# A change to a kernel

A Trainium2 kernel in raw Bass. Each change is traced through the code before it is run; then its result is given, and at the end why.

## The kernel

This version passes the check below. Parts that the changes do not touch are left out, as marked.

~~~python
import concourse.bass as bass
from concourse import mybir
from contextlib import ExitStack
def graph_transformer_layer(
    nc: bass.Bass,
    x: bass.AP,
    src: bass.AP,
    dst: bass.AP,
    edge_type: bass.AP,
    node_type: bass.AP,
    comp_k: bass.AP,
    basis_k: bass.AP,
# ... lines 13 to 24 left out
):
    f32, i32, bf16 = mybir.dt.float32, mybir.dt.int32, mybir.dt.bfloat16
    ALU, ACT, AX = mybir.AluOpType, mybir.ActivationFunctionType, mybir.AxisListType
    P = 128
    N, D = x.shape
    E = src.shape[0]
    T, H, DK, _ = rel_att.shape
    NB = comp_k.shape[1]
# ... lines 33 to 35 left out
    BLOCKS = -(-N // P)
    NP = BLOCKS * P
    CB = 7
    CHUNKS = BLOCKS // CB
    CN = CB * P
    HALF = CN // 2
    assert CHUNKS * CB == BLOCKS and CN % 2 == 0 and HALF <= 512
    G = 32
    NBATCH = G // 4
# ... lines 45 to 48 left out
    TILES = TROWS * TPR
# ... lines 50 to 52 left out
    assert -(-E // P) <= TILES and TILES + BLOCKS - 1 <= P * TPR
    GROUPS = -(-(TILES + BLOCKS - 1) // G)
    IPR = 7
    ITEMS = P * IPR
    assert GROUPS * G <= ITEMS and GROUPS % 2 == 0
    W = D + H
# ... lines 59 to 62 left out
    WORK = 4 * P + 2 * 4 * P + 2 * 4 * D + WR * 4 * W + 2 * IH * P + 3 * IH * P
# ... lines 64 to 70 left out
    with ctx:
        def sb(name, shape, dt=f32):
            return ctx.enter_context(nc.sbuf_tensor(name, shape, dt))
        def pb(name):
            return ctx.enter_context(nc.psum_tensor(name, [P, 512], f32))
        def sem(name):
            return ctx.enter_context(nc.semaphore(name))
        ident = sb("ident", [P, P])
        ones = sb("ones", [1, P])
        lane = sb("lane", [P, P])
        item_no = sb("item_no", [P, IPR])
        type_no = sb("type_no", [96, 1])
        Ba = sb("Ba", [P, NB, D])
        Wl = sb("Wl", [P, D])
# ... lines 85 to 91 stand in the diff
        rows_idx = sb("rows_idx", [P, ITEMS], i32)
        iblk = sb("iblk", [1, ITEMS], i32)
        carries = sb("carries", [1, ITEMS])
        carry = sb("carry", [1, 3 * ITEMS], bf16)
        car = carry[:, :].rearrange("p (k i) -> p k i", k=3)
        kv = sb("kv", [P, 2 * G * 2 * D])
        onehot = sb("onehot", [P, 2 * G * P])
        work = sb("work", [P, WORK])
        seg = sb("seg", [P, 2 * (IH * P + 1)])
        rows8 = sb("rows8", [1, 3 * H * G])
        end_run = sb("end_run", [1, 2 * H * G + 2])
        end_out = sb("end_out", [1, 2 * H * G])
        run_top = sb("run_top", [1, 4 * H])
        cols = sb("cols", [P, 4])
        rise = sb("rise", [P, H])
        idx_now = [sb(f"idx_now{r}", [P, G], i32) for r in range(2)]
# ... lines 108 to 118 left out
        wv = s2.take(WR * 4 * W).rearrange("p (r u w) -> p r u w", r=WR, u=4)
# ... lines 120 to 124 left out
        x_in = [s1.take(CN) for _ in range(2)]
        xT = s1.take(CN)
# ... lines 127 to 129 left out
        w1 = Space(work, WORK)
        ntype = [w1.take(CN, 96).bitcast(i32) for _ in range(2)]
        is_type = [w1.take(CN // 2, 96).bitcast(bf16) for _ in range(2)]
        Bkv = w1.take(NB * 2 * D).rearrange("p (b k d) -> p b k d", b=NB, k=2)
        pri = w1.take(T)
        comp = w1.take(4 * NB, 96)
        comp_r = w1.take(4 * NB, 96)
        comp_p = w1.take(3 * 2 * NB, 96).bitcast(bf16).rearrange("p (k j) -> p k j", k=3)
        comp_s = w1.take(2 * NB, 96).bitcast(bf16)
        bias_in = w1.take(D, 96)
        bias_p = w1.take(3 * D // 2, 96).bitcast(bf16).rearrange("p (k d) -> p k d", k=3)
# ... lines 141 to 143 left out
        coef_kv = h1.take(BLOCKS * 2 * NB)
# ... lines 145 to 171 left out
        x3 = [s3.take(CN) for _ in range(2)]
        xT3 = [s3.take(CN) for _ in range(2)]
        y = [s3.take(CN) for _ in range(2)]
        yo = s3.take(CN)
# ... lines 176 to 178 left out
        stats = s3.take(CB * 6).rearrange("p (c k) -> p c k", c=CB)
        mv = s3.take(CB * 2).rearrange("p (c k) -> p c k", c=CB)
        rstd = s3.take(CB)
        shift = s3.take(CB)
        eps = s3.take(1)
        h3 = Space(onehot, 2 * G * P)
        anb = [h3.take(NB * CN).rearrange("p (b n) -> p b n", b=NB) for _ in range(2)]
        PB = [pb(f"pb{i}") for i in range(8)]
# ... lines 187 to 233 left out
        s_gathered = [[sem(f"s_gathered{r}_{b}") for b in range(NBATCH)] for r in range(2)]
# ... lines 235 to 238 left out
        s_edge_queries = sem("s_edge_queries")
# ... lines 240 to 246 left out
        s_carry_terms = sem("s_carry_terms")
        s_maxima = sem("s_maxima")
        s_weights = sem("s_weights")
        s_rise = sem("s_rise")
        s_rescaled = sem("s_rescaled")
        s_weighted = sem("s_weighted")
# ... lines 253 to 258 stand in the diff
        s_xT3_copied = sem("s_xT3_copied")
        s_products_turned = sem("s_products_turned")
        s_products_copied = sem("s_products_copied")
        s_block_multiplied = sem("s_block_multiplied")
        s_layer_out = sem("s_layer_out")
        s_residual = sem("s_residual")
        s_stats = sem("s_stats")
        s_mean_var = sem("s_mean_var")
        s_deviation = sem("s_deviation")
        s_inverse_deviation = sem("s_inverse_deviation")
        s_shift = sem("s_shift")
        s_normalised = sem("s_normalised")
        s_stored = sem("s_stored")
        block = ctx.enter_context(nc.Block())
        TERMS = 2 * NB
        XU = ((0, 4), (4, CB))
        def slot_uses(slot):
            return len(range(slot, BLOCKS, SLOTS))
        def copied(n):
            return n * RG + (RG if n < BLOCKS - 1 else 2)
# ... lines 279 to 282 left out
        TILES_AT, STARTS_AT, BIAS_AT, QUERIES_AT = 4, 8, 24, BLOCKS - 4
        COLUMNS_AT = [12, 13, 15, 16, 18, 19, 20]
        ITEMS_AT = [34, 35, 37, 38]
        ITEM_TURNS = [(0, 0, 4), (0, 4, IPR), (1, 0, 4), (1, 4, IPR)]
        MX_SCAN, MX_CARRY, MX_TOP, MX_DIFF, MX = 2, 12, 17, 18, 20
        V3 = 3
        XAT = 3
        SUMS = [[12, 13], [14, 15]] + [[2 * k, 2 * k + 1] for k in range(6)]
        ADDS = [[11, 12], [13, 14, 15], [0]] + [[2 * k - 1, 2 * k] for k in range(1, 6)]
# ... lines 292 to 298 stand in the diff
        QBANK = [4, 5, 6, 7, 0, 1, 3]
        QGROUPS = [(0, 2), (2, 4), (4, CB)]
        mark = {}
        def weights_of(b):
            return PB[1][:, b % 2 * 4 * H:(b % 2 + 1) * 4 * H].rearrange("p (u h) -> p u h", u=4)
        def known(g):
            return isinstance(g, int)
        def after(engine, s, base, per, k):
            if known(base) and base * per + k <= 0:
                return
            engine.wait_ge(s, base * per + k)
        def hold(engine):
            engine.wait_ge(s_const, 8)
        def hold_apart(engine):
            engine.sem_inc(s_hold, 1)
        @block.vector
        def _(dve):
# ... lines 316 to 333 left out
            did(v.tensor_tensor(comp_r, comp, comp_p[:, 0, :], ALU.subtract))
            did(v.tensor_copy(comp_p[:, 1, :], comp_r))
            did(v.tensor_tensor(comp_r, comp_r, comp_p[:, 1, :], ALU.subtract))
# ... lines 337 to 344 left out
            def terms(n):
# ... lines 346 to 348 left out
                for b in range(NB):
                    if b % 2 == 0:
                        dve.wait_ge(s_projected, n * 2 + b // 2 + 1)
                    for kind in range(2):
# ... lines 353 to 355 left out
                        if b == 0:
                            v.tensor_scalar(o, of, c, None, ALU.mult).then_inc(s_terms, 1)
                        else:
                            dve.wait_ge(s_terms, n * TERMS + 2 * (b - 1) + kind + 1)
                            v.scalar_tensor_tensor(o, of, c, o, ALU.mult, ALU.add).then_inc(s_terms, 1)
# ... lines 361 to 377 left out
            def starts():
                dve.wait_ge(s_tile_blocks_in, 16)
                tn = tfl[:, TILES:2 * TILES]
                v.tensor_tensor_scan(tcmp, tn, tn, 0.0, ALU.add, ALU.max).then_inc(s_scan, 1)
            def item_column(k):
                dve.wait_ge(s_pair_made, k + 1)
                v.tensor_reduce(fc[:, 0:2, k], pairs[k % 2].rearrange("p (a t) -> p a t", a=2), AX.X,
                                ALU.add).then_inc(s_column, 1)
# ... lines 386 to 402 left out
                    did(v.tensor_copy(bias3[32 * k:32 * k + 32, :], bias_p[32 * k:32 * k + 32, k, :]), "bias")
# ... lines 404 to 442 left out
            last = BLOCKS - 1
            for g in range(2, RG):
                dve.wait_ge(s_table_product, last * RG + g + 1)
                after(dve, s_table_stored[last % SLOTS], last // SLOTS, 16, 0)
                v.tensor_copy(stage_of(last, g), bank_of(g)).then_inc(s_table_split, 1)
            def combine(ch):
                for c0, c1 in QGROUPS:
                    for b in range(1, NB):
                        for c in range(c0, c1):
                            if b == 1:
                                dve.wait_ge(s_q_first, ch * CB + c + 1)
                            else:
                                dve.wait_ge(s_q_terms, (ch * CB + c0) * (NB - 1) + (b - 2) * (c1 - c0) + c - c0 + 1)
                            o = q_all[:, bass.ds((ch * CB + c) * D, D)]
                            v.scalar_tensor_tensor(o, PB[QBANK[c]][:, b * D:(b + 1) * D],
                                                   coef_q[:, bass.ds((ch * CB + c) * NB + b, 1)], o,
                                                   ALU.mult, ALU.add).then_inc(s_q_terms, 1)
# ... lines 460 to 465 left out
            def products(g, par, use, b):
                dve.wait_ge(s_gathered[par][b], use * 64 + 64)
                dve.wait_ge(s_edge_queries, g * NBATCH + b + 1)
# ... lines 469 to 471 left out
            def scores(g, par, b):
                dve.wait_ge(s_products, g * NBATCH + b + 1)
# ... lines 474 to 476 left out
                v.tensor_reduce(sc[:, :, l0:l0 + 4].rearrange("p h l -> p l h"),
                                prod[:, b % 2, :, :].rearrange("p u (h k) -> p u h k", h=H),
                                AX.X, ALU.add).then_inc(s_scores, 1)
# ... lines 480 to 487 left out
            def maxima(g, par, use):
# ... lines 489 to 505 left out
                def carried():
# ... lines 507 to 515 left out
                    step(v.tensor_tensor_scan(ahead, rows8[:, 0:HG], PB[7][0:1, 0:HG], 0.0,
                                              ALU.add, ALU.max))
                    step(v.tensor_tensor_scan(behind[:, ::-1], rows8[:, 3 * HG - 1:2 * HG - 1:-1],
                                              PB[7][0:1, 2 * HG - 1:HG - 1:-1], 0.0, ALU.add, ALU.max))
                    ready()
                    into = rows8[:, HG:2 * HG]
                    step(v.tensor_tensor(eout[:, 0, :, :, :], by_row(end_run[:, 0:HG]), by_row(into), ALU.add))
                    step(v.tensor_tensor(eout[:, 1, :, :, :], by_row(end_run[:, HG + 2:2 * HG + 2]),
                                         by_row(rows8[:, HG + 1:2 * HG + 1]), ALU.add))
                    ready()
                    step(v.tensor_tensor(eout[:, 0, 0, :, 0], run_in, r8[:, 1, :, 0], ALU.add))
                    step(v.memset(eout[:, 1, IH - 1, :, IL - 1:IL], -BIG))
                    assert k[0] == MX_CARRY
                def tops():
# ... lines 530 to 536 left out
                    step(v.tensor_tensor_scan(fwd, sg[:, 0:L], eT, 0.0, ALU.add, ALU.max))
                    ready()
                    step(v.tensor_tensor_scan(bwd[:, ::-1], sg[:, L:0:-1], fwd[:, ::-1], 0.0,
                                              ALU.add, ALU.max))
                    assert k[0] == MX_TOP
                def differences():
                    dve.wait_ge(s_tops_turned, g + 1)
                    step(v.tensor_tensor(diff, score[:, par, :], topT, ALU.subtract))
                    assert k[0] == MX_DIFF
                    step(v.tensor_tensor(delta, run_in, topT[0:1, 0:H * IL:IL], ALU.subtract))
                    ready()
                    v.tensor_copy(run_out, ahead[:, G - 1::G])
                    step(v.tensor_scalar(delta, delta, carries[0:1, bass.ds(g * G, 1)], None, ALU.mult))
                    assert k[0] == MX
                return scans, carried, tops, differences
            def weigh(g, par, b):
                dve.wait_ge(s_weights, g * NBATCH + wave_of[b][1] + 1)
                rows = rows_of(par, b)[:, :, D:2 * D]
                w = wv[:, b % WR, :, :]
                v.tensor_tensor(w[:, :, 0:D].rearrange("p u (h k) -> p u h k", h=H),
                                rows.rearrange("p u (h k) -> p u h k", h=H),
                                weights_of(b).unsqueeze(3).broadcast_to([P, 4, H, DK]), ALU.mult)\
                    .then_inc(s_weighted, 1)
            def blocks_of(g, i, count):
                return nc.values_load_multi_w_load_instructions(
                    iblk[0:1, bass.ds(g * G + i, count)], engines=(dve.engine,), min_val=0,
                    max_val=BLOCKS - 1, skip_runtime_bounds_check_because="clamped when written")[1]
            def rescale(g):
                (blk,) = blocks_of(g, 0, 1)
                a = agg[:, bass.ds(blk * W, W)]
                dve.wait_ge(s_rise, g + 1)
                after(dve, s_added, g, G, 0)
                v.tensor_tensor(a[:, 0:D].rearrange("p (h k) -> p h k", h=H),
                                a[:, 0:D].rearrange("p (h k) -> p h k", h=H),
                                rise[:, :].unsqueeze(2).broadcast_to([P, H, DK]), ALU.mult)\
# ... lines 572 to 578 stand in the diff
                blks = blocks_of(g, first, len(halves) * 2)
# ... lines 580 to 587 stand in the diff
            def merge(a, b):
                for k in range(max(len(a), len(b))):
                    for steps in (a, b):
                        if k < len(steps):
                            steps[k]()
            def group(g, par, use, prev):
                p, gp = 1 - par, g - 1
                scans, carried, tops, differences = maxima(gp, p, use if par else use - 1) if prev else [lambda: 0] * 4
                for s in range(NBATCH):
# ... lines 597 to 600 left out
                    elif s == 0:
                        late = adding(g - 2, ADDS[0]) if prev == 2 else [lambda: 0] * 4
# ... lines 603 to 610 left out
                    elif s == 1:
                        mine()
                        late = adding(g - 2, ADDS[1]) if prev == 2 else [lambda: 0] * 6
# ... lines 614 to 622 left out
                    else:
                        extra = [lambda b=b: weigh(gp, p, b) for b in WEIGHS[s]]
                        adds = adding(gp, ADDS[s])
                        if s == 2:
# ... lines 627 to 630 left out
                            merge(adds, [my_scores])
                        else:
                            merge(adds, [mine] + extra + [my_scores])
            dve.wait_ge(s_stage0, STAGE0)
            group(0, 0, 0, 0)
            group(1, 1, 0, 1)
            with dve.Fori(1, GROUPS // 2) as it:
                group(it * 2, 0, it, 2)
                group(it * 2 + 1, 1, it, 2)
# ... lines 640 to 655 stand in the diff
                ins.then_inc(s, 1)
# ... lines 657 to 662 stand in the diff
                chained(v.tensor_tensor(factor[par], rden.unsqueeze(1).broadcast_to([P, NB, CB, H]),
# ... lines 664 to 670 stand in the diff
                                             factor[par][:, b, c0:c1].unsqueeze(3).broadcast_to([P, c1 - c0, H, DK]),
                                             ALU.mult)
                    pr.then_inc(s_products_made, 1)
            def residual(ch, par):
                after(dve, s_normalised, ch - 1, CB, 0)
                for h, (c0, c1) in enumerate(((0, 4), (4, CB))):
                    dve.wait_ge(s_layer_out, ch * 2 + h + 1)
                    v.scalar_tensor_tensor(y[par][:, c0 * D:c1 * D], PB[4 + 2 * par + h][:, 0:(c1 - c0) * D],
                                           0.0, x3[par][:, c0 * D:c1 * D], ALU.max, ALU.add)\
                        .then_inc(s_residual, 1)
                    dve.wait_ge(s_residual, ch * 2 + h + 1)
                    for c in range(c0, c1):
                        v.bn_stats(stats[:, c, :], y[par][:, c * D:(c + 1) * D]).then_inc(s_stats, 1)
                dve.wait_ge(s_stats, ch * CB + CB)
                after(dve, s_normalised, ch, CB, 0)
# ... lines 686 to 705 stand in the diff
            products3(0, 0)
            stage3(0, 0, first=True)
            stage3(1, 1)
# ... lines 709 to 716 stand in the diff
                after(sp, s_x_turned, ch - 1, 2, 0)
                rest = N - (CHUNKS - 1) * CN - (CB - 1) * P if ch == CHUNKS - 1 else P
                xi = x_in[ch % 2].rearrange("p (c d) -> p c d", c=CB)
                sp.dma_start(xi[:, 0:CB - 1, :],
                             x[ch * CN:ch * CN + (CB - 1) * P, :].rearrange("(c p) d -> p c d", p=P))\
                    .then_inc(s_x_loaded[ch % 2], 16)
                sp.dma_start(xi[0:rest, CB - 1, :], x[ch * CN + (CB - 1) * P:ch * CN + (CB - 1) * P + rest, :])\
                    .then_inc(s_x_loaded[ch % 2], 16)
            def types_chunk(ch):
# ... lines 726 to 728 left out
                many = N - (CHUNKS - 1) * CN if ch == CHUNKS - 1 else CN
                for k in range(3):
                    sp.dma_start(ntype[ch % 2][32 * k:32 * k + T, 0:many],
                                 node_type[ch * CN:ch * CN + many].rearrange("(a n) -> a n", a=1)
# ... lines 733 to 739 left out
            for kind, w in enumerate((basis_k, basis_v)):
# ... lines 741 to 749 left out
            def x_again(ch, par):
                after(sp, s_x_again_turned, ch - 1, CB, 0)
                hold(sp)
                rest = N - (CHUNKS - 1) * CN - (CB - 1) * P if known(ch) and ch == CHUNKS - 1 else P
                xi = x_q[par].rearrange("p (c d) -> p c d", c=CB)
                sp.dma_start(xi[:, 0:CB - 1, :],
                             x[bass.ds(ch * CN, (CB - 1) * P), :].rearrange("(c p) d -> p c d", p=P))\
                    .then_inc(s_x_again[par], 16)
                sp.dma_start(xi[0:rest, CB - 1, :], x[bass.ds(ch * CN + (CB - 1) * P, rest), :])\
                    .then_inc(s_x_again[par], 16)
            def indices(g, par):
                after(sp, s_scores, g - 2, NBATCH, NBATCH)
                hold(sp)
                sp.dma_start(idx_now[par][:, :], rows_idx[:, bass.ds(g * G, G)]).then_inc(s_indices[par], 16)
            def segments(g, par):
# ... lines 765 to 768 left out
                for i in range(IH):
                    sp.dma_start(seg3[:, i, :], item_bias[bass.ds(g * G + i * IL, IL), :]
# ... lines 771 to 781 left out
            for n in range(BLOCKS):
                ch = n // CB + 2
                if n % CB == 2 and ch < CHUNKS:
# ... lines 785 to 788 left out
                if n == BLOCKS - 1:
# ... lines 790 to 795 left out
            assert CHUNKS % 2 == 1
            with sp.Fori(1, CHUNKS // 2) as it:
                x_again(it * 2, 0)
                x_again(it * 2 + 1, 1)
            x_again(CHUNKS - 1, 0)
            with sp.Fori(1, GROUPS // 2) as it:
# ... lines 802 to 805 left out
            sp.wait_ge(s_weighted, (GROUPS - 1) * NBATCH)
            whole = BLOCKS - 1
            rest = N - whole * P
            def load(ch, par):
                after(sp, s_residual, ch - 1, 2, 0)
                hold(sp)
                last = known(ch) and ch == CHUNKS - 1
                n = CB - 1 if last else CB
                xc = x3[par].rearrange("p (c d) -> p c d", c=CB)
                sp.dma_start(xc[:, 0:n, :],
                             x[bass.ds(ch * CN, n * P), :].rearrange("(c p) d -> p c d", p=P))\
                    .then_inc(s_x3_loaded[par], 16)
                if last:
                    sp.dma_start(xc[0:rest, n, :], x[whole * P:N, :]).then_inc(s_x3_loaded[par], 16)
# ... lines 820 to 832 stand in the diff
            with sp.Fori(0, CHUNKS // 2 - 1) as it:
                load(it * 2 + 2, 0)
                store(it * 2)
# ... lines 836 to 844 stand in the diff
            g_.memset(ident[:, :], 0.0).then_inc(s_const, 1)
            g_.memset(ones[:, :], 1.0).then_inc(s_const, 1)
            g_.iota(lane[:, :], [[1, P]], base=0, channel_multiplier=0,
                    allow_small_or_imprecise_dtypes=True).then_inc(s_const, 1)
            g_.iota(item_no[:, :], [[1, IPR]], base=0, channel_multiplier=IPR,
                    allow_small_or_imprecise_dtypes=True).then_inc(s_const, 1)
            for k in range(3):
                pool.wait_ge(s_const, 4 + k)
                g_.iota(type_no[32 * k:32 * k + 32, :], [[0, 1]], base=0, channel_multiplier=1,
                        allow_small_or_imprecise_dtypes=True).then_inc(s_const, 1)
            pool.wait_ge(s_const, 7)
            g_.affine_select(out=ident[:, :], in_=ident[:, :], compare_op=ALU.not_equal, fill=1.0,
# ... lines 857 to 880 left out
            for k in range(3):
                pool.dma_start(bias_in[32 * k:32 * k + 1, :], bias.rearrange("(a d) -> a d", a=1))\
# ... lines 883 to 891 left out
            did(g_.tensor_tensor(tstart, tcmp, tn, ALU.subtract))
            did(g_.tensor_tensor(tcmp, tb, tstart, ALU.subtract))
            did(g_.tensor_copy(tgap[:, 0:1], tcmp[:, 0:1]))
            did(g_.tensor_tensor(tgap[:, 1:TILES], tcmp[:, 1:TILES], tcmp[:, 0:TILES - 1], ALU.subtract))
# ... lines 896 to 918 left out
            did(g_.tensor_tensor(biasr[:, :, 1:P], lanes[:, :, 1:P], lanes[:, :, 0:P - 1], ALU.subtract))
            did(g_.memset(biasr[:, :, 0:1], 1.0))
            did(g_.tensor_scalar(biasr, biasr, 0.0, -BIG, ALU.is_gt, ALU.mult))
            pool.dma_start(item_bias.rearrange("(p c) e -> p c e", c=IPR), biasr).then_inc(s_item_starts, 16)
            for k in range(IPR):
                did(g_.tensor_scalar(lanes[:, k, :], lanes[:, k, :], -1.0, fc[:, 5, k:k + 1],
                                     ALU.mult, ALU.add))
            did(g_.tensor_copy(srcf, irows[:, :, 1, :]))
            did(g_.tensor_copy(etf, irows[:, :, 2, :]))
            did(g_.tensor_scalar(srcf, srcf, float(T), None, ALU.mult))
            g_.tensor_tensor(srcf, srcf, etf, ALU.add).then_inc(s_lanes_rows, 1)
# ... lines 930 to 932 left out
            last = ITEMS - 1
            it_, if_, il_ = krow[:, 0, :], krow[:, 1, :], krow[:, 2, :]
            did(g_.memset(carries[:, 0:1], 0.0))
            did(g_.tensor_tensor(carries[:, 1:], it_[:, 1:], it_[:, 0:last], ALU.subtract))
            did(g_.tensor_scalar(carries[:, 1:], carries[:, 1:], 1.0, None, ALU.is_equal))
            did(g_.tensor_tensor(it_[:, 1:], if_[:, 1:], il_[:, 0:last], ALU.subtract))
            did(g_.tensor_scalar(it_[:, 1:], it_[:, 1:], 0.0, None, ALU.is_equal))
            did(g_.tensor_tensor(carries[:, 1:], carries[:, 1:], it_[:, 1:], ALU.mult))
            did(g_.tensor_tensor(it_, if_, il_, ALU.subtract))
            did(g_.tensor_scalar(it_, it_, 0.0, None, ALU.is_equal))
            did(g_.tensor_tensor(if_, it_, carries[:, :], ALU.mult))
            did(g_.memset(il_[:, last:], 0.0))
            did(g_.tensor_tensor(il_[:, 0:last], it_[:, 0:last], carries[:, 1:], ALU.mult))
            for k, a in enumerate((if_, carries[:, :], il_)):
                did(g_.tensor_scalar(car[:, k, :], a, -1.0, BIG, ALU.add, ALU.mult))
            g_.memset(end_run[:, :], 0.0).then_inc(s_stage0, 1)
            g_.memset(run_top[:, :], 0.0).then_inc(s_stage0, 1)
            for r in range(2):
                g_.memset(seg[:, (r + 1) * (IH * P + 1) - 1:(r + 1) * (IH * P + 1)], -BIG)\
                    .then_inc(s_stage0, 1)
            pool.wait_ge(s_items_turned, 2 * IPR)
            g_.memset(agg[:, :], 0.0).then_inc(s_stage0, 1)
            for r in range(SLOTS):
                pool.wait_ge(s_table_stored[r], 16 * slot_uses(r))
            def gather(g, par, use):
                after(pool, s_indices[par], use, 16, 16)
                for b in range(NBATCH):
                    after(pool, s_weighted, g - 2, NBATCH, b + 1)
# ... lines 961 to 964 left out
                        pool.indirect_dma_start(
                            out=kv[:, o:o + 2 * D], out_offset=None, in_=table,
                            in_offset=bass.IndirectOffsetOnAxis(ap=idx_now[par][:, i:i + 1], axis=0))\
                            .then_inc(s_gathered[par][b], 16)
            gather(0, 0, 0)
            gather(1, 1, 0)
# ... lines 971 to 976 stand in the diff
            act.wait_ge(s_setup, mark["comp_zero"])
            for k in range(3):
                for j, w in enumerate((comp_k, comp_v)):
                    act.dma_start(comp[32 * k:32 * k + T, j * NB:(j + 1) * NB], w).then_inc(s_comp_loaded, 16)
            act.wait_ge(s_setup, mark["rel_zero"])
# ... lines 982 to 989 left out
            def copy_x(ch, u):
                c0, c1 = XU[u]
                act.wait_ge(s_x_turned, ch * 2 + u + 1)
                after(act, s_projected, (ch - 1) * CB + c1, 2, 0)
                a_.activation(xT[:, c0 * P:c1 * P], PB[0][:, 0:(c1 - c0) * P], ACT.Copy).then_inc(s_xT_copied, 1)
            def copy_coefs(ch):
                act.wait_ge(s_coef_product, ch + 1)
                each = (PB[7] if ch == 0 else PB[0])[:, 0:CB * 4 * NB].rearrange("p (c j) -> p c j", c=CB)
                for o, j0, j1 in ((coef_kv, 0, 2 * NB), (ca, 2 * NB, 3 * NB), (coef_q, 3 * NB, 4 * NB)):
                    w = (j1 - j0) * CB
                    cp = a_.activation(o[:, ch * w:(ch + 1) * w].rearrange("p (c j) -> p c j", c=CB),
                                       each[:, :, j0:j1], ACT.Copy)
                cp.then_inc(s_coef_copied, 1)
            def copy_kvT(n):
                act.wait_ge(s_kv_turned, n + 1)
                after(act, s_table_product, n - 1, RG, 0)
                a_.activation(kvT[:, n % 2, :, :].rearrange("p k n -> p (k n)"), PB[1][:, 0:2 * P], ACT.Copy)\
                    .then_inc(s_kvT_copied, 1)
            def copy_table(n, g):
                act.wait_ge(s_table_product, n * RG + g + 1)
                after(act, s_table_stored[n % SLOTS], n // SLOTS, 16, 0)
                a_.activation(stage_of(n, g), bank_of(g), ACT.Copy).then_inc(s_table_copied, 1)
            for n in range(BLOCKS + 2):
# ... lines 1013 to 1016 left out
                if 1 <= n <= BLOCKS:
                    copy_kvT(n - 1)
                if n < BLOCKS and at == 1:
                    copy_x(ch, 1)
                if ch + 1 < CHUNKS:
# ... lines 1022 to 1028 left out
            def copy_again(ch, u):
                c0, c1 = 4 * u, min(4 * u + 4, CB)
                act.wait_ge(s_x_again_turned, ch * CB + c1)
# ... lines 1032 to 1034 left out
            def query_first(ch, final=False):
                for c in range(CB):
                    act.wait_ge(s_q_product, ch * CB + c + 1)
                    hold(act)
                    a_.activation(q_all[:, bass.ds((ch * CB + c) * D, D)], PB[QBANK[c]][:, 0:D], ACT.Copy,
                                  scale=coef_q[:, bass.ds((ch * CB + c) * NB, 1)]).then_inc(s_q_first, 1)
                    if not final and c in (3, CB - 1):
                        copy_again(ch + 1, c // 4)
            def first_hot(b):
                after(act, s_one_hot, b, 1, 0)
                hold(act)
                for u in range(4):
                    square = a_.activation(sq[:, u, :], lane[:, :], ACT.Square,
                                           bias=neg_lane[:, bass.ds(b * 4 + u, 1)])
# ... lines 1049 to 1051 left out
                a_.activation(onehot[:, bass.ds(b * (4 * P), 4 * P)], sq[:, :, :].rearrange("p u e -> p (u e)"),
                              ACT.Relu, bias=1.0, scale=-1.0).then_inc(s_one_hot, 1)
            assert CHUNKS <= NBATCH
            act.wait_ge(s_table_product, BLOCKS * RG)
            act.wait_ge(s_items_copied, 2 * IPR)
            act.wait_ge(s_stage0, STAGE0)
            act.wait_ge(s_coef_copied, CHUNKS)
# ... lines 1059 to 1068 left out
            def one_hot(g, par, b):
                after(act, s_one_hot, g, NBATCH, b)
                hold(act)
                for u in range(4):
                    square = a_.activation(sq[:, u, :], lane[:, :], ACT.Square,
                                           bias=neg_lane[:, bass.ds(g * G + b * 4 + u, 1)])
                square.then_inc(s_squares, 1)
                act.wait_ge(s_squares, g * NBATCH + b + 1)
                after(act, s_item_sums, g - 2, 2 * NBATCH, 2 * b + 2)
                o = (par * G + b * 4) * P
                a_.activation(onehot[:, o:o + 4 * P], sq[:, :, :].rearrange("p u e -> p (u e)"), ACT.Relu,
                              bias=1.0, scale=-1.0).then_inc(s_one_hot, 1)
            def evacuate(g, b):
                act.wait_ge(s_one_hot_turned, g * NBATCH + b + 1)
# ... lines 1083 to 1092 left out
            def exponentials(g, b):
# ... lines 1094 to 1103 left out
                a_.activation(weights_of(b), d, ACT.Exp)
                a_.activation(wv[:, b % WR, :, D:W], d, ACT.Exp).then_inc(s_weights, 1)
            def rise_exp(g):
                act.wait_ge(s_rise_placed, g + 1)
                after(act, s_rescaled, g, 2, 0)
                a_.activation(rise[:, :], PB[7][:, 8:8 + H], ACT.Exp).then_inc(s_rise, 1)
            def group(g, par, prev, final=False):
                for s in range(NBATCH):
# ... lines 1112 to 1120 left out
                    if s + 2 < NBATCH:
                        evacuate(g, s + 2)
                    elif not final:
                        evacuate(g + 1, s + 2 - NBATCH)
                    if s + 3 < NBATCH:
                        if not (known(g) and g == 0):
                            one_hot(g, par, s + 3)
                    elif not final:
                        one_hot(g + 1, 1 - par, s + 3 - NBATCH)
            act.wait_ge(s_q_terms, BLOCKS * (NB - 1))
# ... lines 1131 to 1134 left out
            with act.Fori(1, GROUPS // 2 - 1) as it:
                group(it * 2, 0, True)
                group(it * 2 + 1, 1, True)
            group(GROUPS - 2, 0, True)
            group(GROUPS - 1, 1, True, final=True)
            carry_terms(GROUPS - 1)
            def copy_x3(ch, par):
                for u, (c0, c1) in enumerate(((0, 4), (4, CB))):
                    act.wait_ge(s_x3_turned, ch * CB + c1)
                    after(act, s_layer_out, ch - 1, 2, 0)
                    a_.activation(xT3[par][:, c0 * P:c1 * P], PB[2 + u][:, 0:(c1 - c0) * P], ACT.Copy)\
                        .then_inc(s_xT3_copied, 1)
            exponentials(GROUPS - 1, 0)
            exponentials(GROUPS - 1, 1)
            rise_exp(GROUPS - 1)
            for b in range(2, NBATCH):
                exponentials(GROUPS - 1, b)
            copy_x3(0, 0)
            def copy_products(ch, par, c):
                act.wait_ge(s_products_turned, ch * CB + c + 1)
                after(act, s_block_multiplied, ch, CB, c - 1)
                k = (par * CB + c) % 2
                a_.activation(anT[:, k, :, :].rearrange("p b n -> p (b n)"), PB[k][:, :], ACT.Copy)\
                    .then_inc(s_products_copied, 1)
# ... lines 1159 to 1164 stand in the diff
                    if c == 3 and not first:
                        deviation(ch - 1)
                    if c == XAT + 1 and not final:
                        copy_x3(ch + 1, 1 - par)
                if not final:
                    copy_products(ch + 1, 1 - par, 0)
            copy_products(0, 0, 0)
            stage3(0, 0, first=True)
            stage3(1, 1)
            with act.Fori(1, CHUNKS // 2) as it:
# ... lines 1175 to 1186 stand in the diff
            def turn_x(ch, u):
                if u == 0:
                    pe.wait_ge(s_x_loaded[ch % 2], ch // 2 * 32 + 32)
                bank_free()
                c0, c1 = XU[u]
                for c in range(c0, c1):
                    mm = t_.transpose(PB[0][:, (c - c0) * P:(c - c0 + 1) * P], x_in[ch % 2][:, c * D:(c + 1) * D],
# ... lines 1194 to 1234 left out
            def table_rows(n):
                pe.wait_ge(s_kvT_copied, n + 1)
                for kind, rel in enumerate((att, msg)):
# ... lines 1238 to 1288 left out
            pe.wait_ge(s_coef_copied, CHUNKS)
            pe.wait_ge(s_table_copied, copied(BLOCKS - 1))
# ... lines 1291 to 1301 left out
            pe.wait_ge(s_q_terms, BLOCKS * (NB - 1))
# ... lines 1303 to 1305 left out
            def turn(g, par, b):
                pe.wait_ge(s_one_hot, g * NBATCH + b + 1)
# ... lines 1308 to 1312 left out
            def queries(g, b):
                blks = nc.values_load_multi_w_load_instructions(
                    iblk[0:1, bass.ds(g * G + b * 4, 4)], engines=(pe.engine,), min_val=0,
                    max_val=BLOCKS - 1, skip_runtime_bounds_check_because="clamped when written")[1]
                pe.wait_ge(s_spread_copied, g * NBATCH + b + 1)
# ... lines 1318 to 1321 left out
                mm.then_inc(s_edge_queries, 1)
            def turn_scores(g, par):
                pe.wait_ge(s_scores, g * NBATCH + NBATCH)
# ... lines 1325 to 1354 left out
            def sums(g, par, k, banks=SBANKS):
                b, h = k // 2, k % 2
                pe.wait_ge(s_weighted, g * NBATCH + b + 1)
# ... lines 1358 to 1363 left out
            def group(g, par, prev, final=False):
                gp, p = g - 1, 1 - par
                for s in range(NBATCH):
# ... lines 1367 to 1376 left out
                    if s < 2:
                        halves = SUMS[s] if prev == 2 else []
                        whose = (g - 2, par)
                    else:
                        halves = SUMS[s] if prev else []
# ... lines 1382 to 1392 left out
                    for k in halves[1:]:
# ... lines 1394 to 1397 left out
            def turn_x3(ch, par, use):
                last = known(ch) and ch == CHUNKS - 1
                pe.wait_ge(s_x3_loaded[par], (use + (2 if last else 1)) * 16)
                after(pe, s_xT3_copied, ch, 2, 0)
                for c in range(CB):
                    t_.transpose(PB[2 + c // 4][:, c % 4 * P:(c % 4 + 1) * P],
                                 x3[par][:, c * D:(c + 1) * D], ident[:, :]).then_inc(s_x3_turned, 1)
            group(0, 0, 0)
            group(1, 1, 1)
            with pe.Fori(1, GROUPS // 2 - 1) as it:
                group(it * 2, 0, 2)
                group(it * 2 + 1, 1, 2)
            group(GROUPS - 2, 0, 2)
            group(GROUPS - 1, 1, 2, final=True)
            g = GROUPS - 1
# ... lines 1413 to 1421 left out
            pe.wait_ge(s_products, GROUPS * NBATCH)
            for k in range(2 * NBATCH):
                sums(g, 1, k, LAST_SBANKS)
            pe.wait_ge(s_added, GROUPS * G)
            turn_x3(0, 0, 0)
            def turn_products(ch, par, c):
                if c == 0:
                    pe.wait_ge(s_products_made, 1 if known(ch) and ch == 0 else ch + 2)
                if known(ch) and ch == 0 and c == FIRST_PART:
# ... lines 1431 to 1436 left out
            def stage3(ch, par, use_next=None):
                for c in range(CB):
                    if c + 1 < CB:
                        turn_products(ch, par, c + 1)
                    elif use_next is not None:
                        turn_products(ch + 1, 1 - par, 0)
                    if c % 4 == 0:
                        pe.wait_ge(s_xT3_copied, ch * 2 + c // 4 + 1)
                        after(pe, s_residual, ch - 1, 2, 0)
                    pe.wait_ge(s_products_copied, ch * CB + c + 1)
                    o = PB[4 + 2 * par + c // 4][:, c % 4 * D:(c % 4 + 1) * D]
                    for b in range(NB):
                        mm = t_.matmul(o, anT[:, (par * CB + c) % 2, b, :], Ba[:, b, :],
                                       start=(b == 0), stop=False)
# ... lines 1451 to 1457 stand in the diff
            turn_products(0, 0, 0)
            pe.wait_ge(s_last_weights_loaded, 16 * 5)
            pe.wait_ge(s_setup, mark["bias"])
            stage3(0, 0, 0)
            stage3(1, 1, 1)
            with pe.Fori(1, CHUNKS // 2 - 1) as it:
                stage3(it * 2, 0, it)
                stage3(it * 2 + 1, 1, it + 1)
            stage3(CHUNKS - 3, 0, CHUNKS // 2 - 1)
            stage3(CHUNKS - 2, 1, CHUNKS // 2)
            stage3(CHUNKS - 1, 0)
# ... lines 1469 to 1489 left out
~~~

## The check

Each version is built for the chip and then run in the instruction-level simulator with its race detector on. The run must end, and the outputs must be finite and agree with the reference within bounds. A version can fail by a data race, a semaphore race, a deadlock, NaN or inf, wrong values, a read of memory that it has not written, or a refusal by the build. The simulator fills memory that was never written with NaN and refuses most reads of bytes that still belong to an earlier tile.

## Change 1, to the kernel above

~~~diff
--- before.py
+++ after.py
@@ -85,7 +85,9 @@
         bias_ones = sb("bias_ones", [96, D // 2 + P // 2])
         bias3 = bias_ones[:, 0:D // 2].bitcast(bf16)
         ones3 = bias_ones[:, D // 2:D // 2 + P // 2].bitcast(bf16)
-        q_all = sb("q_all", [P, BLOCKS * D])
+        q_store = sb("q_store", [P, BLOCKS * W])
+        q_all = q_store[:, 0:BLOCKS * D]
+        agg2 = q_store[:, :]
         agg = sb("agg", [P, BLOCKS * W])
         ca = sb("ca", [P, BLOCKS * NB])
         neg_lane = sb("neg_lane", [P, ITEMS])
@@ -253,6 +255,8 @@
         s_item_sums = sem("s_item_sums")
         s_added = sem("s_added")
         s_x3_loaded = [sem(f"s_x3_loaded{r}") for r in range(2)]
+        s_second_zeroed = sem("s_second_zeroed")
+        s_merged = sem("s_merged")
         s_factors = sem("s_factors")
         s_products_made = sem("s_products_made")
         s_x3_turned = sem("s_x3_turned")
@@ -292,7 +296,7 @@
         SBANKS = [4, 5]
         LAST_SBANKS = [4, 5, 0, 2, 3]
         FIRST_PART = 3
-        SPLIT = 4
+        LAST_PARTS = ((0, 4), (4, 6), (6, CB))
         WEIGHS = [[], [], [0, 1], [2], [3], [4], [5, 6], [7]]
         wave_of = {b: (w[0], w[-1]) for w in WEIGHS for b in w}
         STAGE0 = 5
@@ -572,7 +576,7 @@
                     .then_inc(s_rescaled, 1)
                 v.tensor_tensor(a[:, D:W], a[:, D:W], rise[:, :], ALU.mult).then_inc(s_rescaled, 1)
                 dve.wait_ge(s_rescaled, g * 2 + 2)
-            def adding(g, halves, banks=SBANKS):
+            def adding(g, halves, banks=SBANKS, sides=(agg,)):
                 if not halves:
                     return []
                 first = halves[0] * 2
@@ -580,8 +584,11 @@
                 def add(i):
                     if i % 2 == 0:
                         dve.wait_ge(s_item_sums, g * 2 * NBATCH + i // 2 + 1)
-                    after(dve, s_added, g, G, i)
-                    a = agg[:, bass.ds(blks[i - first] * W, W)]
+                    if i > 0 and len(sides) == 2:
+                        after(dve, s_added, g, G, i - 1)
+                    else:
+                        after(dve, s_added, g, G, i)
+                    a = sides[i % len(sides)][:, bass.ds(blks[i - first] * W, W)]
                     v.tensor_tensor(a, a, PB[banks[i // 2 % len(banks)]][:, (i % 2) * 256:(i % 2) * 256 + W],
                                     ALU.add).then_inc(s_added, 1)
                 return [lambda i=i: add(i) for i in range(first, first + len(halves) * 2)]
@@ -640,16 +647,18 @@
             g = GROUPS - 1
             late = adding(g - 1, ADDS[0] + ADDS[1])
             for k, steps in enumerate(maxima(g, 1, GROUPS // 2 - 1)):
+                steps()
                 late[2 * k]()
                 late[2 * k + 1]()
-                steps()
             late[8]()
             late[9]()
             weigh(g, 1, 0)
             rescale(g)
             weigh(g, 1, 1)
+            dve.wait_ge(s_second_zeroed, 1)
             for b in range(NBATCH):
-                merge(adding(g, range(2 * b, 2 * b + 2), LAST_SBANKS), [lambda: weigh(g, 1, b + 2)] if b + 2 < NBATCH else [])
+                merge(adding(g, range(2 * b, 2 * b + 2), LAST_SBANKS, (agg, agg2)),
+                      [lambda: weigh(g, 1, b + 2)] if b + 2 < NBATCH else [])
             dve.wait_ge(s_added, GROUPS * G)
             v.memset(eps, EPS)
             def chained(ins, s, base, k):
@@ -657,6 +666,18 @@
                 dve.wait_ge(s, base + k)
             def products3(ch, par):
                 ag = agg[:, bass.ds(ch * (CB * W), CB * W)].rearrange("p (c w) -> p c w", c=CB)
+                ag2 = agg2[:, bass.ds(ch * (CB * W), CB * W)].rearrange("p (c w) -> p c w", c=CB)
+                def join(k, c0, c1, w0, w1):
+                    v.tensor_tensor(ag[:, c0:c1, w0:w1], ag[:, c0:c1, w0:w1], ag2[:, c0:c1, w0:w1], ALU.add)\
+                        .then_inc(s_merged, 1)
+                begun = known(ch) and ch == 0
+                if begun:
+                    join(0, 0, CB, D, W)
+                    join(1, 0, FIRST_PART, 0, D)
+                    dve.wait_ge(s_merged, 1)
+                else:
+                    join(0, 0, CB, 0, W)
+                    dve.wait_ge(s_merged, ch + 3)
                 chained(v.tensor_scalar(rden, ag[:, :, D:W], 1e-30, None, ALU.max), s_factors, ch * V3, 1)
                 chained(v.reciprocal(rden, rden), s_factors, ch * V3, 2)
                 cab = ca[:, bass.ds(ch * (CB * NB), CB * NB)].rearrange("p (c b) -> p b c", b=NB)
@@ -664,7 +685,12 @@
                                         cab.unsqueeze(3).broadcast_to([P, NB, CB, H]), ALU.mult),
                         s_factors, ch * V3, V3)
                 after(dve, s_products_turned, ch - 1, CB, 0)
-                for c0, c1 in ((0, FIRST_PART), (FIRST_PART, CB)) if known(ch) and ch == 0 else ((0, CB),):
+                if begun:
+                    dve.wait_ge(s_merged, 2)
+                for c0, c1 in ((0, FIRST_PART), (FIRST_PART, CB)) if begun else ((0, CB),):
+                    if begun and c0 > 0:
+                        join(2, c0, c1, 0, D)
+                        dve.wait_ge(s_merged, 3)
                     for b in range(NB):
                         pr = v.tensor_tensor(anb[par][:, b, c0 * D:c1 * D].rearrange("p (c h k) -> p c h k", c=c1 - c0, h=H),
                                              ag[:, c0:c1, 0:D].rearrange("p c (h k) -> p c h k", h=H),
@@ -686,20 +712,43 @@
                 hold_apart(dve)
                 for c in range(CB):
                     v.bn_aggr(mv[:, c, :], stats[:, c, :]).then_inc(s_mean_var, 1)
-            def normalise(ch, par, cs=range(CB)):
+            def normalise(ch, par):
                 dve.wait_ge(s_deviation, ch + 1)
                 v.reciprocal(rstd, rstd).then_inc(s_inverse_deviation, 1)
                 dve.wait_ge(s_inverse_deviation, ch + 1)
-                if len(cs) < CB:
-                    v.scalar_tensor_tensor(shift, mv[:, :, 0], -1.0, rstd, ALU.mult, ALU.mult).then_inc(s_shift, 1)
                 after(dve, s_stored, ch, 16, 0)
-                for c in cs:
+                for c in range(CB):
                     v.tensor_scalar(yo[:, c * D:(c + 1) * D], y[par][:, c * D:(c + 1) * D],
                                     mv[:, c, 0:1], rstd[:, c:c + 1], ALU.subtract, ALU.mult)\
                         .then_inc(s_normalised, 1)
-            def stage3(ch, par, first=False, final=False):
-                if not final:
-                    products3(ch + 1, 1 - par)
+            def finish(ch, par):
+                yl = y[par]
+                for h, (c0, c1) in enumerate(LAST_PARTS):
+                    n = c1 - c0
+                    dve.wait_ge(s_layer_out, ch * 2 + h + 1)
+                    o = PB[4 + 2 * par + c0 // 4][:, c0 % 4 * D:(c0 % 4 + n) * D]
+                    v.scalar_tensor_tensor(yl[:, c0 * D:c1 * D], o, 0.0, x3[par][:, c0 * D:c1 * D],
+                                           ALU.max, ALU.add).then_inc(s_residual, 1)
+                    dve.wait_ge(s_residual, ch * 2 + h + 1)
+                    for c in range(c0, c1):
+                        v.bn_stats(stats[:, c, :], yl[:, c * D:(c + 1) * D]).then_inc(s_stats, 1)
+                    dve.wait_ge(s_stats, ch * CB + c1)
+                    for c in range(c0, c1):
+                        v.bn_aggr(mv[:, c, :], stats[:, c, :]).then_inc(s_mean_var, 1)
+                    dve.wait_ge(s_deviation, ch + h + 1)
+                    v.reciprocal(rstd[:, c0:c1], rstd[:, c0:c1]).then_inc(s_inverse_deviation, 1)
+                    dve.wait_ge(s_inverse_deviation, ch + h + 1)
+                    if h == 1:
+                        v.scalar_tensor_tensor(shift[:, c0:c1], mv[:, c0:c1, 0], -1.0, rstd[:, c0:c1],
+                                               ALU.mult, ALU.mult).then_inc(s_shift, 1)
+                        continue
+                    dve.wait_ge(s_stored, ch * 16)
+                    for c in range(c0, c1):
+                        v.tensor_scalar(yo[:, c * D:(c + 1) * D], yl[:, c * D:(c + 1) * D],
+                                        mv[:, c, 0:1], rstd[:, c:c + 1], ALU.subtract, ALU.mult)\
+                            .then_inc(s_normalised, 1)
+            def stage3(ch, par, first=False):
+                products3(ch + 1, 1 - par)
                 if not first:
                     normalise(ch - 1, 1 - par)
                 residual(ch, par)
@@ -709,8 +758,9 @@
             with dve.Fori(1, CHUNKS // 2) as it:
                 stage3(it * 2, 0)
                 stage3(it * 2 + 1, 1)
-            stage3(CHUNKS - 1, 0, final=True)
-            normalise(CHUNKS - 1, 0, range(SPLIT))
+            normalise(CHUNKS - 2, 1)
+            dve.wait_ge(s_normalised, (CHUNKS - 1) * CB)
+            finish(CHUNKS - 1, 0)
         @block.sync
         def _(sp):
             def x_chunk(ch):
@@ -820,13 +870,9 @@
             def store(ch):
                 sp.wait_ge(s_normalised, ch * CB + CB)
                 hold(sp)
-                last = known(ch) and ch == CHUNKS - 1
-                n = CB - 1 if last else CB
                 oc = yo.rearrange("p (c d) -> p c d", c=CB)
-                sp.dma_start(out[bass.ds(ch * CN, n * P), :].rearrange("(c p) d -> p c d", p=P),
-                             oc[:, 0:n, :]).then_inc(s_stored, 16)
-                if last:
-                    sp.dma_start(out[whole * P:N, :], oc[0:rest, n, :]).then_inc(s_stored, 16)
+                sp.dma_start(out[bass.ds(ch * CN, CN), :].rearrange("(c p) d -> p c d", p=P),
+                             oc[:, :, :]).then_inc(s_stored, 16)
             assert CHUNKS % 2 == 1
             load(0, 0)
             load(1, 1)
@@ -836,9 +882,18 @@
                 load(it * 2 + 3, 1)
                 store(it * 2 + 1)
             load(CHUNKS - 1, 0)
-            for ch in range(CHUNKS - 3, CHUNKS):
+            for ch in range(CHUNKS - 3, CHUNKS - 1):
                 store(ch)
-            sp.wait_ge(s_stored, 16 * (CHUNKS + 1))
+            ch, c1 = CHUNKS - 1, LAST_PARTS[0][1]
+            oc = yo.rearrange("p (c d) -> p c d", c=CB)
+            sp.wait_ge(s_normalised, ch * CB + c1)
+            sp.dma_start(out[ch * CN:ch * CN + c1 * P, :].rearrange("(c p) d -> p c d", p=P),
+                         oc[:, 0:c1, :]).then_inc(s_stored, 16)
+            sp.wait_ge(s_normalised, ch * CB + CB)
+            sp.dma_start(out[ch * CN + c1 * P:whole * P, :].rearrange("(c p) d -> p c d", p=P),
+                         oc[:, c1:CB - 1, :]).then_inc(s_stored, 16)
+            sp.dma_start(out[whole * P:N, :], oc[0:rest, CB - 1, :]).then_inc(s_stored, 16)
+            sp.wait_ge(s_stored, 16 * (CHUNKS + 2))
         @block.gpsimd
         def _(pool):
             g_ = nc.gpsimd
@@ -971,6 +1026,8 @@
             with pool.Fori(1, GROUPS // 2) as it:
                 gather(it * 2, 0, it)
                 gather(it * 2 + 1, 1, it)
+            pool.wait_ge(s_edge_queries, GROUPS * NBATCH)
+            g_.memset(agg2, 0.0).then_inc(s_second_zeroed, 1)
         @block.scalar
         def _(act):
             a_ = nc.scalar
@@ -1159,6 +1216,17 @@
             def deviation(ch):
                 act.wait_ge(s_mean_var, ch * CB + CB)
                 a_.activation(rstd, mv[:, :, 1], ACT.Sqrt, bias=eps[:, 0:1]).then_inc(s_deviation, 1)
+            def finish(ch, par):
+                for h, (c0, c1) in enumerate(LAST_PARTS):
+                    act.wait_ge(s_mean_var, ch * CB + c1)
+                    a_.activation(rstd[:, c0:c1], mv[:, c0:c1, 1], ACT.Sqrt, bias=eps[:, 0:1])\
+                        .then_inc(s_deviation, 1)
+                    if h == 1:
+                        act.wait_ge(s_shift, 1)
+                        act.wait_ge(s_stored, ch * 16)
+                        for c in range(c0, c1):
+                            a_.activation(yo[:, c * D:(c + 1) * D], y[par][:, c * D:(c + 1) * D], ACT.Identity,
+                                          bias=shift[:, c:c + 1], scale=rstd[:, c:c + 1]).then_inc(s_normalised, 1)
             def stage3(ch, par, first=False, final=False):
                 for c in range(1, CB):
                     copy_products(ch, par, c)
@@ -1175,12 +1243,7 @@
                 stage3(it * 2, 0)
                 stage3(it * 2 + 1, 1)
             stage3(CHUNKS - 1, 0, final=True)
-            deviation(CHUNKS - 1)
-            act.wait_ge(s_shift, 1)
-            act.wait_ge(s_stored, (CHUNKS - 1) * 16)
-            for c in range(SPLIT, CB):
-                a_.activation(yo[:, c * D:(c + 1) * D], y[0][:, c * D:(c + 1) * D], ACT.Identity,
-                              bias=shift[:, c:c + 1], scale=rstd[:, c:c + 1]).then_inc(s_normalised, 1)
+            finish(CHUNKS - 1, 0)
         @block.tensor
         def _(pe):
             t_ = nc.tensor
@@ -1451,7 +1514,7 @@
                     mm.then_inc(s_block_multiplied, 1)
                     t_.matmul(o, xT3[par][:, c * P:(c + 1) * P], Wl[:, :], start=False, stop=False)
                     mm = t_.matmul(o, ones3, bias3, start=False, stop=True)
-                    if c in (3, CB - 1):
+                    if c in ((3, CB - 1) if use_next is not None else (3, 5, CB - 1)):
                         mm.then_inc(s_layer_out, 1)
                     if c == XAT and use_next is not None:
                         turn_x3(ch + 1, 1 - par, use_next)
~~~

### Trace

1. Hunks in order.
- `q_all` becomes a view of `q_store` [P, BLOCKS*W], and `agg2` is all of it.
- New `s_second_zeroed` and `s_merged`.
- `SPLIT` gives way to `LAST_PARTS = ((0,4),(4,6),(6,CB))`.
- `adding` takes `sides` and may wait one count less.
- In the last group `steps()` precedes `late`; the last adds use (agg, agg2) behind a new wait.
- `products3` joins agg2 into agg.
- DVE `normalise` loses `cs`. New DVE `finish`: PB[4]/PB[5], y, stats, mv, rstd, shift, yo.
- SP stores the last chunk in three DMAs.
- Pool zeroes agg2. ACT gains `finish`.
- PE increments `s_layer_out` at c = 3, 5, 6 in the last chunk.

2. agg2 lifetime. Could Pool's memset overwrite queries still in use? It follows `pool.wait_ge(s_edge_queries, GROUPS * NBATCH)`, the full count of `mm.then_inc(s_edge_queries, 1)`. The writers of q_all are covered too: PE waited `s_q_terms >= BLOCKS * (NB - 1)` before the edge groups. DVE waits `s_second_zeroed >= 1` before its first agg2 add. All of BLOCKS*W is zeroed, so no byte is unwritten. Growth is BLOCKS*H floats per partition; the dimensions are not printed, so no total can be formed. Memset on GpSimd into SBUF is legal.

3. Relaxed add chain. i=0 waits g*G. i=1 (agg2) waits g*G+0. i=2 (agg) waits g*G+1, so item 0 has landed. i=17 waits g*G+16, so items 0 to 15 have landed, item 15 being the previous agg2 item. i=31 waits for 30 completions, covering item 29. Each item's predecessor on its own side is complete. The opposite side is a different tensor. `rescale(g)` touches only agg, and waits `s_rescaled` before any of these adds, while agg2 carries nothing yet. The sum agg+agg2 is therefore the old value up to rounding order.

4. Reordered `steps()`. ADDS[0]+ADDS[1] = [11..15], ten items, late[0..9]; all are still called. Could the order deadlock? SBANKS holds two halves, so PE's sum of half 13 would need half 11 added. Whether PE puts that sum ahead of the transposes which `scans` awaits is in lines 1413 to 1421 and 489 to 505, left out. The printed lines do not decide it.

5. Joins. ch 0: join(0) gives s_merged 1, join(1) gives 2, join(2) gives 3. Denominators are read after wait 1, products of columns 0 to 2 after wait 2, columns 3 to 6 after wait 3. ch 1: the join gives 4 = ch+3. Last chunk: CHUNKS+2 = ch+3. The adds beforehand closed with `s_added >= GROUPS * G`. Operands are SBUF at partition 0 with equal shapes. Part 2 does not write the D:W columns that join(0) finished.

6. Last chunk counters, ch = CHUNKS-1. Deviations before `finish` number CHUNKS-1 = ch: `deviation(ch - 1)` runs at c==3 of the final ACT stage. Then the waits are ch+1, ch+2, ch+3, matched by three Sqrts. The reciprocal counts match likewise. s_mean_var thresholds are ch*7+4, +6, +7. s_layer_out thresholds are ch*2+1, +2, +3, matched by PE's three increments, since only `stage3(CHUNKS - 1, 0)` has use_next None. The old rstd and mv users are finished by `dve.wait_ge(s_normalised, (CHUNKS - 1) * CB)` and the deviation wait inside normalise.

7. s_normalised has two incrementers. Can ACT's two fill SP's wait for ch*7+4 early? ACT's part needs `s_shift`, issued on DVE after the four part-0 tensor_scalars; the Trainium skill's DVE page says the next operation does not start until the pipe empties when a drain applies, and its PSUM page calls the VectorE queue strict FIFO. Further DVE waits on later work lie between. The increments of part 0 thus precede s_shift. SP's second wait uses all seven. Total: closed.

8. s_stored: (CHUNKS-1)*16 before the last chunk, then 3*16, giving 16*(CHUNKS+2). The first new store starts only after DVE passed `s_stored >= ch*16`, so ACT's identical wait cannot be met by substitutes. yo columns 0 to 3 being read by that DMA are disjoint from columns 4 to 6 being written.

9. PSUM in the last chunk, par 0. PE writes c=0..3 to PB[4] and c=4,5,6 to PB[5] (`PB[4 + 2 * par + c // 4]`). Part 0 is signalled at c=3, after which PE leaves PB[4]. Part 1 is signalled at c=5, and DVE then reads `PB[4 + 2 * par + c0 // 4]`, i.e. PB[5][:, 0:2*D]. What does PE do next? c=6: `c % 4 == 0` is false, so the s_residual wait is skipped; the only wait is `pe.wait_ge(s_products_copied, ch * CB + c + 1)`. It then issues NB+2 matmuls into PB[5][:, 2*D:3*D].

10. Does anything tie c=6 to DVE's part 1 read? s_products_copied comes from ACT's `copy_products(ch, par, 6)`, which waits for s_products_turned and s_block_multiplied, both PE counts. ACT's `finish` comes after those copies. DVE waits only s_layer_out >= ch*2+2, met by c=5; c=6 raises the third count. So a PE write and a DVE read of one bank, on all 128 partitions, are unordered. Before the change the halves (0,4),(4,7) matched the banks.

11. Do disjoint columns save it? The PSUM page of the Trainium skill says disjoint columns of one bank and quadrant still collide between TensorE and VectorE, with wrong data and an error; only different banks or quadrants are clean. The kernel's own `wave_of[b][1] + 1` wait, holding weigh(0) until both batches of its wave are written to PB[1], is consistent with guarding by bank. In time, DVE's part 0 chain may delay the read past c=6, but no line orders it.

12. ACT Identity with pointer scale and bias is legal; shift[4:6] and rstd[4:6] are complete through s_shift and the reciprocal wait.

13. Weighing: aliasing, joins and counters hold. The possible reorder deadlock rests on unseen lines. The established defect is the PB[5] pair: `finish` part 1 reads while PE accumulates c=6. A detector that checks order by bank should report it; one comparing bytes only, or actual overlap only, could let it through. The forecast is a PSUM bank conflict.

Verdict before the run: it fails with a data race (chance of passing: 34 in 100).

### Result

The version failed with a data race.

~~~text
PsumBankConflict: PSUM bank conflict (core 0): DVE READ(pb5) and the earlier PE WRITE(pb5) both use PSUM bank 5, partitions 0-31, and nothing orders them: the earlier instruction is PE instruction #4171 and engine DVE is only synchronized with PE instructions through #4165.
Prior Instruction I-12683 :  PE Matmult out=[dt.float32@pb5_set+256:[[512, 128], [1, 128]]] in=[dt.bfloat16@bias_ones_set:[[256, 96], [1, 128]], dt.bfloat16@bias_ones_set+128:[[256, 96], [1, 128]]] start_tensor_calc=False stop_tensor_calc=True tile_size=(128, 128) tile_position=(0, 0)  update:S[s_layer_out]++1
Current Instruction I-3915 : DVE TensorScalarPtr wait:S[s_layer_out]>=14 out=[dt.float32@kv_set+4096:[[16384, 128], [1, 256]]] in=[dt.float32@pb5_set:[[512, 128], [1, 256]], 0, dt.float32@kv_set+512:[[16384, 128], [1, 256]]] op0=AluOpType.max reverse0=False op1=AluOpType.add reverse1=False apply_transpose=False is_tensor_scalar_addr=False is_scalar_tensor_tensor=True is_tensor_tensor_scan=False negate_second_output=False  update:S[s_residual]++1
~~~

## Trying a fix

Steps 9 to 11 found this. The wait `s_layer_out>=14` is `ch * 2 + 2` with ch = 6, reached at c = 5 (PE #4165). PE #4171 is the c = 6 bias matmul into `pb5_set+256`. The repair moves c = 6 to PB[3], which ACT has already emptied.

~~~diff
--- before.py
+++ after.py
@@ -728,4 +728,6 @@
                     dve.wait_ge(s_layer_out, ch * 2 + h + 1)
                     o = PB[4 + 2 * par + c0 // 4][:, c0 % 4 * D:(c0 % 4 + n) * D]
+                    if h == 2:
+                        o = PB[3][:, 0:n * D]
                     v.scalar_tensor_tensor(yl[:, c0 * D:c1 * D], o, 0.0, x3[par][:, c0 * D:c1 * D],
                                            ALU.max, ALU.add).then_inc(s_residual, 1)
@@ -1509,4 +1511,6 @@
                     pe.wait_ge(s_products_copied, ch * CB + c + 1)
                     o = PB[4 + 2 * par + c // 4][:, c % 4 * D:(c % 4 + 1) * D]
+                    if use_next is None and c == CB - 1:
+                        o = PB[3][:, 0:D]
                     for b in range(NB):
                         mm = t_.matmul(o, anT[:, (par * CB + c) % 2, b, :], Ba[:, b, :],
~~~

Each part of the last chunk now has its own bank: PB[4], PB[5], PB[3]. At c = 4 PE waits for `s_xT3_copied` at ch*2+2, so ACT's last read of PB[3] is over, and no `turn_x3` follows. The start flag of the first c = 6 matmul opens a fresh group there. No semaphore count changes. The remaining risk is a use of PB[3] in a left-out line, or a later fault around `s_normalised` or `s_stored`; both look unlikely. Chance of passing: 88 in 100.

The patched version passed the check.

The pass confirms that moving c = 6 to PB[3], for writer and reader alike, leaves no access that the detector finds unordered; the patched version was not run on a chip. It cures the fault and adds no wait: the `s_xT3_copied` wait at c = 4 already covers ACT's read of PB[3]. The three-part hand-off stays, so PE may still work on c = 6 while DVE reads part 1. That no left-out line touches PB[3] at that time rests on the pass, not on the printed code.

## Why change 1 failed

PSUM is guarded by bank and quadrant, not by address; the rule comes from the Trainium skill's PSUM page, and the detector applies it. Before the change the halves `((0, 4), (4, CB))` coincided with the banks, and the second signal came at c = 6, after PE's last write there. On a chip, the page says, a TensorE write that overlaps a VectorE read raises `PSUM_COLLISION`, and the read mostly returns wrong data. A chip is exposed whenever the two overlap.

The trace in hindsight. The forecast was right, by the true cause. Steps 9 and 10 decided it, and step 11 rightly refused disjoint columns as a defence. Step 4 rested on left-out lines and stayed open. The patched version leaves the reordered `steps()` untouched and passes, so no deadlock arose there in the simulator. The same pass is consistent with the joins, the relaxed add chain and the counters of steps 3 and 5 to 8 as the trace had them, though it tests none of them alone. That settles nothing about the chip.

To carry over. When a hand-off from PE to VectorE or ScalarE is split into smaller parts, check every PE write to the bank and quadrants that the reader uses. Either the parts lie in different banks or quadrants, or each such write is ordered against the read: the reader waits for it, or it waits for the reader. Disjoint columns do not help.
